# A change to a kernel

A Trainium2 kernel in raw Bass. Each change is traced through the code before it is run; then its result is given, and at the end why.

## The inputs

From the reference program:

~~~python
kernel_name = 'mk_lm_tower_d1_tok_ids1024_r4_1a863f'
~~~

The reference program's inputs, by name, type and shape:

~~~text
x: int32 [4, 512]
L0_tok_v: float32 [512, 1]
L0_tok_Wk: float32 [256, 256]
L0_tok_Wq: float32 [256, 256]
L0_tok_Wv: float32 [256, 256]
L0_attn_qkv_w: float32 [768, 256]
L0_attn_qkv_b: float32 [768]
L0_attn_out_w: float32 [256, 256]
L0_attn_out_b: float32 [256]
L0_ffn_W1: float32 [1024, 256]
L0_ffn_b1: float32 [1024]
L0_ffn_W2: float32 [256, 1024]
L0_ffn_b2: float32 [256]
L0_ffn_scale: float32 []
~~~

## The kernel

This version passes the check below. Parts that the changes do not touch are left out, as marked.

~~~python
from contextlib import ExitStack
from itertools import islice
import numpy as np
import concourse.bass as bass
from concourse import mybir
F32 = mybir.dt.float32
F32R = mybir.dt.float32r
I32 = mybir.dt.int32
ALU = mybir.AluOpType
ACT = mybir.ActivationFunctionType
AX = mybir.AxisListType
P = 128
B, T = 4, 512
D = 256
HID = 1024
HEADS, HD = 16, 16
NT = T // P
ND = D // P
NH = HID // P
GH = 4
NG = HEADS // GH
GR = GH * HD
VW = 32
MAXROW = 96
STK = MAXROW + 2
SLOTS = 3
LEAD = 24
WIDE = 44
GELUS = 4
EPS = 1e-5
PROBS = 3
RING = 2
def tower_kernel(nc, A):
    ctx = ExitStack()
    with ctx:
        def sb(name, shape, dt=F32):
            return ctx.enter_context(nc.sbuf_tensor(name, shape, dt))
        def sem(name):
            return ctx.enter_context(nc.semaphore(name))
# ... lines 40 to 42 left out
        row_id = sb("row_id", [P, ND])
        minus_half = sb("minus_half", [P, NT])
        toep = [sb(f"toep_{c}", [P, T], F32R) for c in "hl"]
        g_mat = [sb(f"g_mat_{c}", [P, ND, D], F32R) for c in "hl"]
# ... lines 47 to 51 left out
        out_bias = sb("out_bias", [P, D])
        b1_col = sb("b1_col", [P, NH])
        b2_row = sb("b2_row", [P, D])
        scale = sb("scale", [P, 1])
# ... lines 56 to 70 left out
        rstd = sb("rstd", [P, NT])
        table_switch = sb("table_switch", [P, 1])
        k_stack = sb("k_stack", [P, SLOTS, GH * T], F32R)
        q_stack = sb("q_stack", [P, SLOTS, GH * T], F32R)
# ... lines 75 to 82 left out
        def cut(pool, at, *shape):
            n = int(np.prod(shape))
            names = " ".join(f"d{i}" for i in range(len(shape)))
            sizes = {f"d{i}": s for i, s in enumerate(shape[1:], 1)}
            v = pool[:, at:at + n]
            return v if len(shape) == 1 else v.rearrange(f"p ({names}) -> p {names}", **sizes)
        mixT = xT
        qgT = [hidT[c][:, 0:ND, :] for c in range(2)]
        ev = cut(pool_a, 2560, NT, 2, D)
        tri = [k * T - P * (k * (k - 1) // 2) for k in range(NT)]
        att = [cut(pool_a, 0, 1280), cut(pool_a, 1280, 1280)]
        w1_now = [cut(pool_a, 0, ND, HID), cut(pool_a, 2048, ND, HID)]
        w2_now = [cut(pool_a, 4096, NH, D), cut(pool_a, 6144, NH, D)]
        probs_ring = probs[:, :].rearrange("p (s h n) -> p s h n", s=PROBS, h=GH)
        w1_full = probs[:, 2048:4096].rearrange("p (j n) -> p j n", j=ND)
        w2_full = probs[:, 4096:6144].rearrange("p (k n) -> p k n", k=NH)
        gelu = probs[:, 0:2048].rearrange("p (k n) -> p k n", k=GELUS)
        wstage = probs[:, :]
        def pb(name, shape):
            return ctx.enter_context(nc.psum_tensor(name, shape, F32))
        bank = [pb(f"bank{n}", [P, T])[:, :] for n in range(8)]
        QG, MIX, EV, ATT, TOK = (0, 1, 2, 3), (0, 1), (2, 3, 0, 1), (2, 3, 0, 1), (2, 3, 0, 1)
        TURN, QK, V = ((2, 3), (4, 5), (2, 3)), (4, 5, 4, 5), (2, 3)
        ODD, SUM, UP = 4, (0, 1, 6, 7), (2, 3, 4, 5)
        def max_bank(n):
            return (4 if n < LEAD else 3) + n % 3
        def scoresT_bank(n):
            return n % 3 if n < WIDE else (2, 0, 1, 3, 5)[(n - WIDE) % 5]
        idx_in = sem("idx_in")
        cols_in = sem("cols_in")
        small_loaded = sem("small_loaded")
        w_loaded = [sem(f"w_loaded{i}") for i in range(4)]
        consts = sem("consts")
        split_h, split_l = sem("split_h"), sem("split_l")
        g_made, g_split_h = sem("g_made"), sem("g_split_h")
        v_set, stacks_set = sem("v_set"), sem("stacks_set")
        idx_ready = sem("idx_ready")
        S = {n: sem(n) for n in (
            "onehot_made", "qg_sum", "mix_sum", "ev_sum", "qg_made", "mix_h", "mix_l", "ev_made",
            "att_sum", "att_masked", "att_h", "att_l", "tok_sum", "tok_made",
            "tok_eps", "tok_rstd", "tok_normed", "h_eps", "h_rstd", "h_normed", "turned", "xT_h", "xT_l", "odd_turned", "odd_made",
            "qk_sum", "qk_h", "qk_l", "v_sum", "v_made",
            "scores", "reduced", "max_turned", "max_h", "max_l",
            "scoresT", "exped", "pv_done", "attT_made", "att_turned", "recip", "att_out",
# ... lines 127 to 133 left out
        def seq_waits(eng, b, ahead=0):
            def wait(name, k):
                eng.wait_ge(S[name], b * COUNT[name] + (ahead * COUNT[name] + k))
            return wait
        COUNT = dict(
            onehot_made=6, qg_sum=4, mix_sum=2, ev_sum=4, qg_made=4, mix_h=2, mix_l=2, ev_made=4,
            att_sum=4, att_masked=4, att_h=4, att_l=4, tok_sum=4, tok_made=4,
            tok_eps=1, tok_rstd=1, tok_normed=4, h_eps=2, h_rstd=2, h_normed=4, turned=6, xT_h=6, xT_l=6, odd_turned=1, odd_made=1,
            qk_sum=4, qk_h=4, qk_l=4, v_sum=2, v_made=4,
            scores=64, reduced=64, max_turned=4, max_h=4, max_l=4,
            scoresT=64, exped=64, pv_done=16, attT_made=4, att_turned=4, recip=4, att_out=4,
# ... lines 145 to 147 left out
        def f32(ap):
            return ap.bitcast(F32)
        SPLITS = [(toep, 0, T, 0), (wvT, T, ND * D, 0), (wqkvT, 1024, ND * 3 * D, 1), (woT, 2560, ND * D, 1)]
        def flat(t):
            v = t[:]
            return v if len(v.shape) == 2 else v.rearrange("p a b -> p (a b)")
        block = ctx.enter_context(nc.Block())
        @block.sync
        def _(sp):
            sp.dma_start(idx_row[:, :], A["idx"][0].partition_broadcast(P)).then_inc(idx_in, 16)
            sp.dma_start(idx_col_i[:, :], A["idx_cols"]).then_inc(cols_in, 16)
            sp.dma_start(wstage[:, 3072:3584].rearrange("p (k n) -> p k n", k=ND),
# ... lines 160 to 176 left out
            sp.wait_ge(S["onehot_made"], ND)
            sp.dma_start(idx_row[:, :], A["idx"][1].partition_broadcast(P)).then_inc(idx_in, 16)
            sp.wait_ge(stacks_set, 2)
            def k_rows(g):
                for slot, part in enumerate((0, 1, 0)):
                    sp.dma_start(f32(k_stack[HD * slot:HD * (slot + 1), g % SLOTS, :]),
                                 f32(qk[part][GR * (g % 2):GR * (g % 2 + 1), 2 + g // 2, :])).then_inc(stack_in[g], 16)
            def q_rows(g):
                for slot, part in enumerate((0, 0, 1)):
                    sp.dma_start(f32(q_stack[HD * slot:HD * (slot + 1), g % SLOTS, :]),
                                 f32(qk[part][GR * (g % 2):GR * (g % 2 + 1), g // 2, :])).then_inc(stack_in[g], 16)
            def first_stacks(wait):
                wait("qk_h", 1)
                wait("qk_l", 1)
                k_rows(0)
                wait("qk_h", 2)
                wait("qk_l", 2)
                q_rows(0)
                k_rows(1)
                q_rows(1)
            first_stacks(seq_waits(sp, 0))
            with sp.Fori(0, B) as b:
                wait = seq_waits(sp, b)
                def stack_max(g):
                    wait("max_h", g + 1)
                    wait("max_l", g + 1)
                    for part in range(2):
                        sp.dma_start(f32(q_stack[MAXROW + part:MAXROW + part + 1, g % SLOTS, :]),
                                     f32(neg_max[part][:, g % 2, :])).then_inc(max_in[g], 16)
                seq_waits(sp, b, 1)("onehot_made", ND)
                sp.dma_start(idx_row[:, :], A["idx"][b + 2].partition_broadcast(P)).then_inc(idx_in, 16)
                wait("qk_h", 4)
                wait("qk_l", 4)
                k_rows(2)
                q_rows(2)
# ... lines 212 to 228 left out
        def _(pool):
            pool.memset(ident[:, :], 0.0).then_inc(consts, 1)
            pool.memset(causal[:, :], 1.0).then_inc(consts, 1)
            pool.memset(minus_half[:, :], -0.5).then_inc(consts, 1)
            pool.iota(iota_free[:, :], [[1, D]], base=0, channel_multiplier=0,
                      allow_small_or_imprecise_dtypes=True).then_inc(consts, 1)
# ... lines 235 to 250 left out
            pool.wait_ge(small_loaded, 16 * 6)
            def inverse_std(wait, norm, part, first, last):
                wait(f"{norm}_eps", part + 1)
                pool.tensor_tensor(rstd[:, first:last], var_eps[:, first:last], minus_half[:, first:last], ALU.pow)\
                    .then_inc(S[f"{norm}_rstd"], 1)
# ... lines 256 to 276 left out
        def _(act):
            for j in range(ND):
                act.wait_ge(g_made, j + 1)
                act.activation(g_mat[0][:, j, :], bank[j][:, 0:D], ACT.Copy).then_inc(g_split_h, 1)
            def tok_operands_high(wait):
                for j in range(ND):
                    for part in range(2):
                        wait("qg_sum", 2 * j + part + 1)
                        act.activation(qgT[part][:, j, :], bank[QG[2 * j + part]], ACT.Copy).then_inc(S["qg_made"], 1)
                for j in range(ND):
                    wait("mix_sum", j + 1)
                    act.activation(mixT[0][:, j, :], bank[MIX[j]], ACT.Copy).then_inc(S["mix_h"], 1)
                for i in range(NT):
                    wait("ev_sum", i + 1)
                    act.activation(ev[:, i, :, :], bank[EV[i]], ACT.Copy).then_inc(S["ev_made"], 1)
                for k in range(NT):
                    wait("att_masked", k + 1)
                    act.activation(att[0][:, tri[k]:tri[k] + T - P * k], bank[ATT[k]][:, P * k:T], ACT.Copy)\
                        .then_inc(S["att_h"], 1)
            def tok_out(wait, i):
                wait("tok_sum", i + 1)
                act.activation(tok[:, i, :], bank[TOK[i]][:, 0:D], ACT.Copy, bias=0.001)\
                    .then_inc(S["tok_made"], 1)
            def turned_high(wait, n, j):
                wait("turned", ND * n + j + 1)
                act.activation(xT[0][:, j, :], bank[TURN[n][j]], ACT.Copy).then_inc(S["xT_h"], 1)
            def qk_high(wait, n):
                f = (2, 0, 3, 1)[n]
                wait("qk_sum", n + 1)
                act.activation(qk[0][:, f, :], bank[QK[n]], ACT.Identity, bias=qk_bias[:, f:f + 1])\
                    .then_inc(S["qk_h"], 1)
            first = seq_waits(act, 0)
            tok_operands_high(first)
            for i in range(NT):
                tok_out(first, i)
            for j in range(ND):
                turned_high(first, 0, j)
            act.wait_ge(small_loaded, 16 * 6)
            for n in range(4):
                qk_high(first, n)
            with act.Fori(0, B) as b:
                wait, wait_next = seq_waits(act, b), seq_waits(act, b, 1)
                def max_high(g):
                    wait("max_turned", g + 1)
                    act.activation(neg_max[0][:, g % 2, :], bank[7][0:GH * NT, 0:P], ACT.Copy, scale=-1.0)\
                        .then_inc(S["max_h"], 1)
                tok_operands_high(wait_next)
# ... lines 324 to 326 left out
                    if i == 0:
                        max_high(0)
                for s in range(NG * NT):
                    g, kb = s // NT, s % NT
                    for i in range(GH):
                        n = GH * s + i
                        wait("scoresT", n + 1)
                        if s >= PROBS and i == 0:
                            wait("pv_done", s - PROBS + 1)
                        act.activation(probs_ring[:, s % PROBS, i, :], bank[scoresT_bank(n)], ACT.Exp,
                                       scale=float(HD) ** -0.5).then_inc(S["exped"], 1)
                        if i == 1 and kb == 2 and g + 1 < NG:
                            max_high(g + 1)
                        if i == 1 and kb == 1 and g >= 1:
                            wait("pv_done", NT * g)
                            act.activation(attT[:, :], bank[6], ACT.Copy).then_inc(S["attT_made"], 1)
                    if s == 12:
                        turned_high(wait, 1, 0)
                act.activation(table_switch[:, 0:1], minus_half[:, 0:1], ACT.Gelu)
                wait("pv_done", NT * NG)
                act.activation(attT[:, :], bank[6], ACT.Copy).then_inc(S["attT_made"], 1)
                turned_high(wait, 1, 1)
                for i in range(4):
                    if i < ND:
                        turned_high(wait, 2, i)
                    wait("w1_made", i + 1)
                    cols = slice(D * i, D * (i + 1))
                    act.activation(w1_now[0][:, :, cols], w1_full[:, :, cols], ACT.Copy).then_inc(S["w1_h"], 1)
                def w2_high(j):
                    wait("w2_made", j + 1)
                    act.activation(w2_now[0][:, j::ND, :], w2_full[:, j::ND, :], ACT.Copy).then_inc(S["w2_h"], 1)
                def hidden_high(k):
                    if k >= RING:
                        wait("hid_used", k - RING + 1)
                    act.wait_ge(S["gelu_made"], b * NH + k + 1)
                    act.activation(hidT[0][:, k % RING, :], gelu[:, k % GELUS, :], ACT.Copy).then_inc(S["hid_h"], 1)
                for k in range(NH):
                    wait("hid_sum", k + 1)
                    if k >= GELUS:
                        wait("hid_l", k - GELUS + 1)
                    act.activation(gelu[:, k % GELUS, :], bank[UP[k % 4]], ACT.Gelu, bias=b1_col[:, k:k + 1])\
                        .then_inc(S["gelu_made"], 1)
                    if k:
                        hidden_high(k - 1)
                    if k < ND:
                        w2_high(k)
                for j in range(ND):
                    turned_high(wait_next, 0, j)
                hidden_high(NH - 1)
                for n in range(4):
                    qk_high(wait_next, n)
                    if n == 1:
                        act.activation(table_switch[:, 0:1], minus_half[:, 0:1], ACT.Exp)
        @block.vector
        def _(dve):
            def one_hot(step, seq):
                if step < ND:
                    dve.tensor_scalar(onehotT[:, step, :], idx_row[:, :],
                                      row_id[:, step:step + 1], None, ALU.is_equal).then_inc(S["onehot_made"], 1)
                else:
                    i = step - ND
                    dve.tensor_scalar(onehot[:, i, :], iota_free[:, :], idx_col[:, bass.ds(seq * NT + i, 1)], None,
                                      ALU.is_equal).then_inc(S["onehot_made"], 1)
            dve.wait_ge(cols_in, 16)
            dve.tensor_copy(idx_col[:, :], idx_col_i[:, :]).then_inc(idx_ready, 1)
            dve.wait_ge(idx_in, 16)
            dve.wait_ge(consts, 7)
            dve.wait_ge(idx_ready, 1)
            for step in range(6):
                one_hot(step, 0)
            def weight_low(n):
                dst, at, width, _ = SPLITS[n]
                dve.wait_ge(split_h, n + 1)
                dve.tensor_tensor(flat(dst[1]), wstage[:, at:at + width], f32(flat(dst[0])), ALU.subtract)\
                    .then_inc(split_l, 1)
            for j in range(ND):
                dve.wait_ge(g_split_h, j + 1)
                dve.tensor_tensor(g_mat[1][:, j, :], bank[j][:, 0:D], f32(g_mat[0][:, j, :]), ALU.subtract)\
                    .then_inc(split_l, 1)
            for n in (0, 1):
                weight_low(n)
            def mix_low(wait, j):
                wait("mix_h", j + 1)
                dve.tensor_tensor(mixT[1][:, j, :], bank[MIX[j]], f32(mixT[0][:, j, :]), ALU.subtract)\
                    .then_inc(S["mix_l"], 1)
            def att_mask(wait, k):
                wait("att_sum", k + 1)
                diag = bank[ATT[k]][:, P * k:P * (k + 1)]
                dve.tensor_tensor(diag, diag, causal[:, :], ALU.mult).then_inc(S["att_masked"], 1)
            def att_low(wait, k):
                wait("att_h", k + 1)
                cols = slice(tri[k], tri[k] + T - P * k)
                dve.tensor_tensor(att[1][:, cols], bank[ATT[k]][:, P * k:T], f32(att[0][:, cols]),
                                  ALU.subtract).then_inc(S["att_l"], 1)
            def row_stats(wait, src, made, i):
                wait(made, i + 1)
                dve.bn_stats(stats[:, i, :], src[:, i, :])
            def variance(norm, first, last):
                dve.drain()
                for i in range(first, last):
                    dve.bn_aggr(mean_var[:, i, :], stats[:, i, :])
                dve.drain()
                dve.tensor_scalar(var_eps[:, first:last], mean_var[:, first:last, 1], EPS, None, ALU.add)\
                    .then_inc(S[f"{norm}_eps"], 1)
            def apply_norm(wait, dst, src, norm, part, first, last):
                wait(f"{norm}_rstd", part + 1)
                for i in range(first, last):
                    dve.tensor_scalar(dst[:, i, :], src[:, i, :], mean_var[:, i, 0:1], rstd[:, i:i + 1],
                                      ALU.subtract, ALU.mult).then_inc(S[f"{norm}_normed"], 1)
            def turned_low(wait, n, j):
                wait("xT_h", ND * n + j + 1)
                dve.tensor_tensor(xT[1][:, j, :], bank[TURN[n][j]], f32(xT[0][:, j, :]),
                                  ALU.subtract).then_inc(S["xT_l"], 1)
            def qk_low(wait, n):
                f = (2, 0, 3, 1)[n]
                wait("qk_h", n + 1)
                dve.scalar_tensor_tensor(out=qk[1][:, f, :], in0=bank[QK[n]],
                                         scalar=qk_bias[:, f:f + 1], in1=f32(qk[0][:, f, :]),
                                         op0=ALU.add, op1=ALU.subtract).then_inc(S["qk_l"], 1)
            def values(wait, i):
                wait("v_sum", i // 2 + 1)
                dve.tensor_tensor(
                    v_ext[:, i, :, 0:HD],
                    bank[V[i // 2]][:, D * (i % 2):D * (i % 2 + 1)].rearrange("p (h d) -> p h d", d=HD),
                    v_bias[:, :].rearrange("p (h d) -> p h d", d=HD), ALU.add).then_inc(S["v_made"], 1)
            first = seq_waits(dve, 0)
            for j in range(ND):
                mix_low(first, j)
            for k in range(NT):
                att_mask(first, k)
                if k:
                    att_low(first, k - 1)
            att_low(first, NT - 1)
            dve.wait_ge(idx_in, 32)
            for step in range(6):
                one_hot(step, 1)
            for i in range(NT):
                row_stats(first, tok, "tok_made", i)
            variance("tok", 0, NT)
            for n in (2, 3):
                weight_low(n)
            apply_norm(first, tok_n, tok, "tok", 0, 0, NT)
            for j in range(ND):
                turned_low(first, 0, j)
            dve.wait_ge(small_loaded, 16 * 6)
            dve.wait_ge(v_set, 1)
            for n in (0, 1):
                qk_low(first, n)
            for i in range(NT):
                values(first, i)
            for n in (2, 3):
                qk_low(first, n)
            with dve.Fori(0, B) as b:
                wait, wait_next = seq_waits(dve, b), seq_waits(dve, b, 1)
                def max_of(n):
                    g = n // (GH * NT)
                    at = n % (GH * NT)
                    wait("scores", n + 1)
                    dve.reduce_max(row_max[:, g % 2, at:at + 1], bank[max_bank(n)], axis=AX.X)\
                        .then_inc(S["reduced"], 1)
                def max_low(g):
                    wait("max_h", g + 1)
                    dve.scalar_tensor_tensor(out=neg_max[1][:, g % 2, :], in0=bank[7][0:GH * NT, 0:P], scalar=-1.0,
                                             in1=f32(neg_max[0][:, g % 2, :]), op0=ALU.mult, op1=ALU.subtract)\
                        .then_inc(S["max_l"], 1)
                def normalise(g):
                    wait("att_turned", g + 1)
                    o = bank[7].rearrange("p (n h w) -> p n h w", n=NT, h=GH)
                    dve.reciprocal(inv_sum[:, :, :], o[:, :, :, HD]).then_inc(S["recip"], 1)
                    wait("recip", g + 1)
                    dve.tensor_tensor(
                        xn[:, :, GR * g:GR * (g + 1)].rearrange("p n (h d) -> p n h d", h=GH), o[:, :, :, 0:HD],
                        inv_sum[:, :, :].unsqueeze(3).broadcast_to([P, NT, GH, HD]), ALU.mult)\
                        .then_inc(S["att_out"], 1)
                MG = GH * NT
                for n in range(4):
                    max_of(n)
                for j in range(ND):
                    max_of(4 + j)
                    mix_low(wait_next, j)
                for n in range(6, 10):
                    max_of(n)
                for k in range(NT):
                    att_mask(wait_next, k)
                    max_of(10 + 2 * k)
                    if k:
                        att_low(wait_next, k - 1)
                    max_of(11 + 2 * k)
                att_low(wait_next, NT - 1)
                for n in range(18, NG * MG):
                    max_of(n)
                    if n % MG == (3 if n < 2 * MG else 2):
                        max_low(n // MG - 1)
                    if n == 3 * MG - 1:
                        normalise(0)
                normalise(1)
                max_low(NG - 1)
                turned_low(wait, 1, 0)
                for i in range(NT):
                    row_stats(wait_next, tok, "tok_made", i)
                variance("tok", 0, NT)
                normalise(2)
                apply_norm(wait_next, tok_n, tok, "tok", 0, 0, NT)
                normalise(3)
                turned_low(wait, 1, 1)
                for i in range(NT):
                    wait("bias_added", i + 1)
                    wait("proj_sum", i + 1)
                    dve.tensor_tensor(h[:, i, :], bank[i][:, 0:D], h[:, i, :], ALU.add).then_inc(S["resid"], 1)
                    if i == 0:
                        row_stats(wait, h, "resid", 0)
                        variance("h", 0, 1)
                for i in range(1, NT):
                    row_stats(wait, h, "resid", i)
                variance("h", 1, NT)
                apply_norm(wait, xn, h, "h", 0, 0, 1)
                wait("odd_turned", 1)
                dve.tensor_scalar(odd_scaled[:, :, :], bank[ODD].rearrange("p (j n) -> p j n", n=P)[:, 0:ND, 2:18:2],
                                  scale[:, 0:1], None, ALU.mult).then_inc(S["odd_made"], 1)
                apply_norm(wait, xn, h, "h", 1, 1, NT)
                wait("odd_made", 1)
                dve.wait_ge(w1_in, b * 16 + 16)
                for i in range(4):
                    wait("bcast", i // 2 + 1)
                    for j in range(ND):
                        last = dve.scalar_tensor_tensor(
                            out=w1_full[:, j, D * i:D * (i + 1)], in0=bank[6 + i // 2][:, D * (i % 2):D * (i % 2 + 1)],
                            scalar=odd_scaled[:, j, i:i + 1], in1=w1_full[:, j, D * i:D * (i + 1)],
                            op0=ALU.mult, op1=ALU.add)
                    last.then_inc(S["w1_made"], 1)
                    if i < ND:
                        turned_low(wait, 2, i)
                def w2_fold(j):
                    for i in range(4):
                        wait("bcast", 2 + i // 2 + 1)
                        last = dve.scalar_tensor_tensor(
                            out=w2_full[:, j::ND, 64 * i:64 * (i + 1)],
                            in0=bank[i // 2][:, D * (i % 2):D * (i % 2 + 1)].rearrange("p (q r) -> p r q", r=4),
                            scalar=odd_scaled[:, j, 4 + i:5 + i], in1=w2_full[:, j::ND, 64 * i:64 * (i + 1)],
                            op0=ALU.mult, op1=ALU.add)
                    last.then_inc(S["w2_made"], 1)
                def w2_low(j):
                    wait("w2_h", j + 1)
                    dve.tensor_tensor(w2_now[1][:, j::ND, :], w2_full[:, j::ND, :], f32(w2_now[0][:, j::ND, :]),
                                      ALU.subtract).then_inc(S["w2_l"], 1)
                dve.wait_ge(w2_in, b * 16 + 16)
                w2_fold(0)
                w2_fold(1)
                w2_low(0)
                dve.wait_ge(idx_in, b * 16 + 48)
                for k in range(NH):
                    if k == 1:
                        w2_low(1)
                    if 2 <= k:
                        one_hot(k - 2, b + 2)
                    if k == NH - 1:
                        for j in range(ND):
                            turned_low(wait_next, 0, j)
                    wait("hid_h", k + 1)
                    if k >= RING:
                        wait("hid_used", k - RING + 1)
                    dve.tensor_tensor(hidT[1][:, k % RING, :], gelu[:, k % GELUS, :], f32(hidT[0][:, k % RING, :]),
                                      ALU.subtract).then_inc(S["hid_l"], 1)
                for n in (0, 1):
                    qk_low(wait_next, n)
                for i in range(NT):
                    values(wait_next, i)
                for i in range(NT):
                    wait("b2_added", i + 1)
                    wait("hid_used", NH)
                    dve.tensor_tensor(h[:, i, :], bank[SUM[i]][:, 0:D], h[:, i, :], ALU.add)\
                        .then_inc(S["out_made"], 1)
                for n in (2, 3):
                    qk_low(wait_next, n)
        @block.tensor
        def _(pe):
            def split_product(out, lhs, rhs, inner):
                passes = [(k, a, c) for k in range(inner) for a, c in ((0, 0), (0, 1), (1, 0))]
                for n, (k, a, c) in enumerate(passes):
                    last = pe.matmul(out, lhs(a, k), rhs(c, k), start=(n == 0), stop=(n == len(passes) - 1))
                return last
            wq = wstage[:, 3072:3584].rearrange("p (k n) -> p k n", k=ND)
            wk = wstage[:, 3584:4096].rearrange("p (k n) -> p k n", k=ND)
            pe.wait_ge(w_loaded[2], 32)
            for j in range(ND):
                for k in range(ND):
                    last = pe.matmul(bank[j][:, 0:D], wq[:, k, P * j:P * (j + 1)], wk[:, k, :],
                                     start=(k == 0), stop=(k == ND - 1))
                last.then_inc(g_made, 1)
            def qg_product(j, part):
                for k in range(ND):
                    last = pe.matmul(bank[QG[2 * j + part]], g_mat[part][:, k, P * j:P * (j + 1)],
                                     onehotT[:, k, :], start=(k == 0), stop=(k == ND - 1))
                last.then_inc(S["qg_sum"], 1)
            def mix_product(wait, j):
                wait("qg_made", j + 1)
                for part in range(2):
                    for k in range(NT):
                        last = pe.matmul(bank[MIX[j]][:, P * k:T], onehot[:, k, P * j:P * (j + 1)],
                                         toep[part][:, 0:T - P * k], start=(part == 0 and k == 0),
                                         stop=(part == 1 and k == NT - 1))
                last.then_inc(S["mix_sum"], 1)
            def ev_product(wait, i):
                if i < 2:
                    wait("qg_made", i + 3)
                else:
                    wait("mix_l", i - 1)
                for part in range(2):
                    for k in range(ND):
                        last = pe.matmul(bank[EV[i]][:, D * part:D * (part + 1)],
                                         onehotT[:, k, P * i:P * (i + 1)], wvT[part][:, k, :],
                                         start=(k == 0), stop=(k == ND - 1))
                last.then_inc(S["ev_sum"], 1)
            def att_product(wait, k):
                wait("ev_made", k + 1)
                wait("mix_l", ND)
                split_product(bank[ATT[k]][:, P * k:T], lambda a, j: mixT[a][:, j, P * k:P * (k + 1)],
                              lambda c, j: qgT[c][:, j, P * k:T], ND).then_inc(S["att_sum"], 1)
            def tok_product(wait, i):
                wait("att_h", i + 1)
                wait("att_l", i + 1)
                split_product(bank[TOK[i]][:, 0:D],
                              lambda a, k: att[a][:, tri[k] + P * (i - k):tri[k] + P * (i - k + 1)],
                              lambda c, k: ev[:, k, c, :], i + 1).then_inc(S["tok_sum"], 1)
            pe.wait_ge(split_l, ND + 2)
            pe.wait_ge(consts, 7)
            first = seq_waits(pe, 0)
            first("onehot_made", 6)
            for j in range(ND):
                for part in range(2):
                    qg_product(j, part)
            for j in range(ND):
                mix_product(first, j)
# ... lines 660 to 664 left out
                tok_product(first, i)
            def turn(n, src, j, wait_block=None):
                for i in range(NT):
                    if wait_block:
                        wait_block(i)
                    last = pe.transpose(bank[TURN[n][j]][:, P * i:P * (i + 1)],
                                        src[:, i, P * j:P * (j + 1)], ident[:, :])
                last.then_inc(S["turned"], 1)
            def value_products():
                for i in range(NT):
                    last = split_product(bank[V[i // 2]][:, D * (i % 2):D * (i % 2 + 1)],
                                         lambda a, k: xT[a][:, k, P * i:P * (i + 1)],
                                         lambda c, k: wqkvT[c][:, k, 2 * D:3 * D], ND)
                    if i % 2:
                        last.then_inc(S["v_sum"], 1)
            def qk_product(wait, n):
                f = (2, 0, 3, 1)[n]
                if n >= 2:
                    wait("qk_l", n - 1)
                split_product(bank[QK[n]], lambda a, k: wqkvT[a][:, k, P * f:P * (f + 1)],
                              lambda c, k: xT[c][:, k, :], ND).then_inc(S["qk_sum"], 1)
            first("tok_normed", NT)
            for j in range(ND):
                turn(0, tok_n, j)
            pe.wait_ge(split_l, ND + len(SPLITS))
            pe.wait_ge(v_set, 2)
            first("xT_h", ND)
            first("xT_l", ND)
            for n in (0, 1):
                qk_product(first, n)
            value_products()
            for n in (2, 3):
                qk_product(first, n)
            with pe.Fori(0, B) as b:
                wait, wait_next = seq_waits(pe, b), seq_waits(pe, b, 1)
                def scores_for_max(n):
                    g, hd, i = n // (GH * NT), n // NT % GH, n % NT
                    if n < 2:
                        wait("qk_l", n + 3)
                    elif n >= 3:
                        wait("reduced", n - 2)
                    if n % (GH * NT) == 0:
                        pe.wait_ge(stack_in[g], b * 96 + 96)
                    at = T * hd
                    pe.matmul(bank[max_bank(n)], q_stack[0:80, g % SLOTS, at + P * i:at + P * (i + 1)],
                              k_stack[0:80, g % SLOTS, at:at + T], start=True, stop=True).then_inc(S["scores"], 1)
                def turn_max(g):
                    wait("reduced", GH * NT * (g + 1))
                    if g == 1:
                        wait("max_l", 1)
                    elif g >= 2:
                        wait("att_out", g - 1)
                    pe.transpose(bank[7][0:GH * NT, 0:P], row_max[:, g % 2, :], ident[:, :])\
                        .then_inc(S["max_turned"], 1)
                def scoresT_block(s, i):
                    g, kb, n = s // NT, s % NT, GH * s + i
                    if kb == 0 and i == 0:
                        pe.wait_ge(max_in[g], b * 32 + 32)
                    if n == 0:
                        wait_next("tok_made", NT)
                    elif n >= 3:
                        wait("exped", n - 2 if n < WIDE + 3 else n - 4)
                    if n == WIDE:
                        wait("reduced", NG * MG)
                    pe.matmul(bank[scoresT_bank(n)], k_stack[0:STK, g % SLOTS, T * i + P * kb:T * i + P * (kb + 1)],
                              q_stack[0:STK, g % SLOTS, T * i:T * (i + 1)], start=True, stop=True)\
                        .then_inc(S["scoresT"], 1)
                def weigh_values(s):
                    g, kb = s // NT, s % NT
                    if s == 0:
                        wait("reduced", LEAD)
                    wait("exped", GH * (s + 1))
                    if kb == 0 and g >= 1:
                        wait("attT_made", g)
                    for i in range(GH):
                        last = pe.matmul(bank[6][VW * i:VW * (i + 1), :], v_ext[:, kb, GH * g + i, :],
                                         probs_ring[:, s % PROBS, i, :], start=(kb == 0), stop=(kb == NT - 1))
                    last.then_inc(S["pv_done"], 1)
                def turn_out(g):
                    wait("attT_made", g + 1)
                    if g + 1 < NG:
                        wait("max_l", g + 2)
                    else:
                        wait("att_out", g)
                    for i in range(NT):
                        last = pe.transpose(bank[7][:, P * i:P * (i + 1)], attT[:, P * i:P * (i + 1)], ident[:, :])
                    last.then_inc(S["att_turned"], 1)
                MG = GH * NT
                left = iter(range(NG * MG))
                def more_scores(count):
                    for n in islice(left, count):
                        scores_for_max(n)
                wait_next("onehot_made", 6)
                wait("v_made", NT)
                for j in range(ND):
                    for part in range(2):
                        qg_product(j, part)
                        more_scores(1)
                for j in range(ND):
                    mix_product(wait_next, j)
                    more_scores(1)
                for i in range(NT):
                    ev_product(wait_next, i)
                    more_scores(1)
                for k in range(NT):
                    att_product(wait_next, k)
                    more_scores(2)
                for i in range(NT):
                    tok_product(wait_next, i)
                    more_scores(1 if i < 2 else 2)
                    if i == 0:
                        turn_max(0)
                for s in range(NG * NT):
                    g, kb = s // NT, s % NT
                    for i in range(GH):
                        scoresT_block(s, i)
                        more_scores(1)
                        if i == 1 and kb == 2 and g + 1 < NG:
                            turn_max(g + 1)
                    if kb == 1 and g >= 1:
                        turn_out(g - 1)
                    if s:
# ... lines 787 to 791 left out
                def project(k, i):
                    for n, (a, c) in enumerate(((0, 0), (0, 1), (1, 0))):
                        last = pe.matmul(bank[i][:, 0:D], xT[a][:, k, P * i:P * (i + 1)], woT[c][:, k, :],
                                         start=(k == 0 and n == 0), stop=(k == ND - 1 and n == 2))
                    return last
                wait("xT_h", ND + 1)
# ... lines 798 to 808 left out
                for j in range(ND):
                    last = pe.transpose(bank[ODD][:, P * j:P * (j + 1)], xn[:, 0, P * j:P * (j + 1)], ident[:, :])
                last.then_inc(S["odd_turned"], 1)
                def broadcast(n):
                    for i in range(2):
                        token = 2 * (2 * n + i) + 1
                        last = pe.matmul(bank[(6, 7, 0, 1)[n]][:, D * i:D * (i + 1)],
                                         ident[:, token:token + 1].broadcast_to([P, P]), xn[:, 0, :],
                                         start=True, stop=True)
                    last.then_inc(S["bcast"], 1)
# ... lines 819 to 826 left out
                def up(k):
                    if k % 2 == 0:
                        wait("w1_h", k // 2 + 1)
                        wait("w1_l", k // 2 + 1)
                    if k >= 4:
                        wait("gelu_made", k - 3)
                    split_product(bank[UP[k % 4]], lambda a, j: w1_now[a][:, j, P * k:P * (k + 1)],
                                  lambda c, j: xT[c][:, j, :], ND).then_inc(S["hid_sum"], 1)
                AHEAD = 4
                for k in range(AHEAD):
                    up(k)
                for k in range(NH):
                    if k < ND:
                        wait("w2_h", k + 1)
# ... lines 841 to 843 left out
                    for i in range(NT):
                        for n, (a, c) in enumerate(((0, 0), (0, 1), (1, 0))):
                            last = pe.matmul(bank[SUM[i]][:, 0:D],
                                             hidT[a][:, k % RING, P * i:P * (i + 1)], w2_now[c][:, k, :],
                                             start=(k == 0 and n == 0), stop=(k == NH - 1 and n == 2))
# ... lines 849 to 856 left out
                    if k == 5:
                        wait("gelu_made", NH)
                        wait_next("xT_h", ND)
                        wait_next("xT_l", ND)
# ... lines 861 to 884 left out
def kernel(**inputs):
# ... lines 886 to 892 left out
    for name, a in laid.items():
        a = np.ascontiguousarray(a)
        arrays[f"in_{name}_dram"] = a
        A[name] = nc.dram_tensor(f"in_{name}_dram", a.shape, mybir.dt.from_np(a.dtype), kind="ExternalInput").ap()
    A["out"] = nc.dram_tensor("out_dram", (B, T, D), F32, kind="ExternalOutput").ap()
# ... lines 898 to 901 left out
~~~

## The check

Each version is built for the chip and then run in the instruction-level simulator with its race detector on. The run must end, and the outputs must be finite and agree with the reference within bounds. A version can fail by a data race, a semaphore race, a deadlock, NaN or inf, wrong values, a read of memory that it has not written, or a refusal by the build. The simulator fills memory that was never written with NaN and refuses most reads of bytes that still belong to an earlier tile.

## Change 1, to the kernel above

~~~diff
--- before.py
+++ after.py
@@ -102,7 +102,7 @@
             return ctx.enter_context(nc.psum_tensor(name, shape, F32))
         bank = [pb(f"bank{n}", [P, T])[:, :] for n in range(8)]
         QG, MIX, EV, ATT, TOK = (0, 1, 2, 3), (0, 1), (2, 3, 0, 1), (2, 3, 0, 1), (2, 3, 0, 1)
-        TURN, QK, V = ((2, 3), (4, 5), (2, 3)), (4, 5, 4, 5), (2, 3)
+        TURN, QK, V = ((2, 3), (4, 5), (2, 3)), (4, 5, 2, 3), (2, 3)
         ODD, SUM, UP = 4, (0, 1, 6, 7), (2, 3, 4, 5)
         def max_bank(n):
             return (4 if n < LEAD else 3) + n % 3
@@ -342,13 +342,14 @@
                             act.activation(attT[:, :], bank[6], ACT.Copy).then_inc(S["attT_made"], 1)
                     if s == 12:
                         turned_high(wait, 1, 0)
-                act.activation(table_switch[:, 0:1], minus_half[:, 0:1], ACT.Gelu)
                 wait("pv_done", NT * NG)
                 act.activation(attT[:, :], bank[6], ACT.Copy).then_inc(S["attT_made"], 1)
+                act.activation(table_switch[:, 0:1], minus_half[:, 0:1], ACT.Gelu)
                 turned_high(wait, 1, 1)
                 for i in range(4):
-                    if i < ND:
-                        turned_high(wait, 2, i)
+                    if i == 2:
+                        for j in range(ND):
+                            turned_high(wait, 2, j)
                     wait("w1_made", i + 1)
                     cols = slice(D * i, D * (i + 1))
                     act.activation(w1_now[0][:, :, cols], w1_full[:, :, cols], ACT.Copy).then_inc(S["w1_h"], 1)
@@ -366,12 +367,13 @@
                         wait("hid_l", k - GELUS + 1)
                     act.activation(gelu[:, k % GELUS, :], bank[UP[k % 4]], ACT.Gelu, bias=b1_col[:, k:k + 1])\
                         .then_inc(S["gelu_made"], 1)
+                    if k == NH - 1:
+                        for j in range(ND):
+                            turned_high(wait_next, 0, j)
                     if k:
                         hidden_high(k - 1)
                     if k < ND:
                         w2_high(k)
-                for j in range(ND):
-                    turned_high(wait_next, 0, j)
                 hidden_high(NH - 1)
                 for n in range(4):
                     qk_high(wait_next, n)
@@ -457,14 +459,10 @@
                 if k:
                     att_low(first, k - 1)
             att_low(first, NT - 1)
-            dve.wait_ge(idx_in, 32)
-            for step in range(6):
-                one_hot(step, 1)
             for i in range(NT):
                 row_stats(first, tok, "tok_made", i)
             variance("tok", 0, NT)
-            for n in (2, 3):
-                weight_low(n)
+            weight_low(2)
             apply_norm(first, tok_n, tok, "tok", 0, 0, NT)
             for j in range(ND):
                 turned_low(first, 0, j)
@@ -476,6 +474,10 @@
                 values(first, i)
             for n in (2, 3):
                 qk_low(first, n)
+            weight_low(3)
+            dve.wait_ge(idx_in, 32)
+            for step in range(6):
+                one_hot(step, 1)
             with dve.Fori(0, B) as b:
                 wait, wait_next = seq_waits(dve, b), seq_waits(dve, b, 1)
                 def max_of(n):
@@ -515,7 +517,7 @@
                 att_low(wait_next, NT - 1)
                 for n in range(18, NG * MG):
                     max_of(n)
-                    if n % MG == (3 if n < 2 * MG else 2):
+                    if n % MG == (1 if n < 2 * MG else 2) and n > MG:
                         max_low(n // MG - 1)
                     if n == 3 * MG - 1:
                         normalise(0)
@@ -554,8 +556,8 @@
                             scalar=odd_scaled[:, j, i:i + 1], in1=w1_full[:, j, D * i:D * (i + 1)],
                             op0=ALU.mult, op1=ALU.add)
                     last.then_inc(S["w1_made"], 1)
-                    if i < ND:
-                        turned_low(wait, 2, i)
+                for j in range(ND):
+                    turned_low(wait, 2, j)
                 def w2_fold(j):
                     for i in range(4):
                         wait("bcast", 2 + i // 2 + 1)
@@ -579,7 +581,7 @@
                         w2_low(1)
                     if 2 <= k:
                         one_hot(k - 2, b + 2)
-                    if k == NH - 1:
+                    if k == NH - 2:
                         for j in range(ND):
                             turned_low(wait_next, 0, j)
                     wait("hid_h", k + 1)
@@ -680,13 +682,13 @@
             def qk_product(wait, n):
                 f = (2, 0, 3, 1)[n]
                 if n >= 2:
-                    wait("qk_l", n - 1)
+                    wait("v_made", 2 * n - 2)
                 split_product(bank[QK[n]], lambda a, k: wqkvT[a][:, k, P * f:P * (f + 1)],
                               lambda c, k: xT[c][:, k, :], ND).then_inc(S["qk_sum"], 1)
             first("tok_normed", NT)
             for j in range(ND):
                 turn(0, tok_n, j)
-            pe.wait_ge(split_l, ND + len(SPLITS))
+            pe.wait_ge(split_l, ND + 3)
             pe.wait_ge(v_set, 2)
             first("xT_h", ND)
             first("xT_l", ND)
@@ -695,13 +697,12 @@
             value_products()
             for n in (2, 3):
                 qk_product(first, n)
+            pe.wait_ge(split_l, ND + len(SPLITS))
             with pe.Fori(0, B) as b:
                 wait, wait_next = seq_waits(pe, b), seq_waits(pe, b, 1)
                 def scores_for_max(n):
                     g, hd, i = n // (GH * NT), n // NT % GH, n % NT
-                    if n < 2:
-                        wait("qk_l", n + 3)
-                    elif n >= 3:
+                    if n >= 3:
                         wait("reduced", n - 2)
                     if n % (GH * NT) == 0:
                         pe.wait_ge(stack_in[g], b * 96 + 96)
@@ -755,9 +756,10 @@
                     for n in islice(left, count):
                         scores_for_max(n)
                 wait_next("onehot_made", 6)
-                wait("v_made", NT)
                 for j in range(ND):
                     for part in range(2):
+                        if j:
+                            wait("qk_l", 3 + part)
                         qg_product(j, part)
                         more_scores(1)
                 for j in range(ND):
~~~

### Trace

1. The hunks, in order.
 - QK: banks for n=2,3 go from 4,5 to 2,3, which V, TURN[0], UP, QG, EV, ATT and TOK also use.
 - ACT: the Gelu `table_switch` moves after the last `attT` copy. `turned_high(wait, 2, j)` moves to i==2. `turned_high(wait_next, 0, j)` moves to k==NH-1, before `hidden_high(6)`.
 - DVE preamble: `one_hot(step, 1)` with its `idx_in` wait and `weight_low(3)` move behind `qk_low(3)`.
 - DVE loop: the `max_low` condition becomes `n % MG == (1 if n < 2 * MG else 2) and n > MG`.
 - DVE: `turned_low(wait, 2, j)` moves after all four w1 folds, and `turned_low(wait_next, 0, j)` moves from k==7 to k==6.
 - PE: `qk_product` waits `v_made` 2n-2. The `split_l` wait is divided into ND+3 and ND+4. `scores_for_max` loses its `qk_l` wait and the top of the loop loses `v_made`. `qg_product` with j=1 gains `qk_l` 3+part.

2. Does qk_product overwrite values in banks 2,3? For n=2 the wait is `v_made` 2, so `values` 0 and 1, both reading V[0]=bank 2, are done. For n=3 the wait is `v_made` 4, which covers bank 3. In the preamble `value_products()` precedes both on PE, and DVE runs `values` before `qk_low(2)`, so no cycle arises there. The loop placement of products 2 and 3 falls in left-out lines.

3. Who protects banks 2,3 when the next loop pass begins? `qg_product(1, part)` writes bank 2 then bank 3, after `qk_l` 3 then 4. `qk_low` waits `qk_h` n+1 first, so both readers are finished. Closed by `wait("qk_l", 3 + part)`.

4. Are banks 4,5 free for scores 0 and 1? They now hold QK n=0,1. Score 0 waits `stack_in[0]` at b*96+96, and for the first pass that needs `q_rows(0)`, issued after `wait("qk_l", 2)`. Score 1 follows on PE. The refill for later passes is in left-out lines.
 The dropped `v_made` wait is implied for `weigh_values`: PE has already waited `v_made` 4 in `qk_product(3)`.

5. Does the late `weight_low(3)` race with reuse of `wstage`? It reads columns 2560 to 3071 of `probs`. Exp writes those only in slot 1, after scoresT matmuls that PE issues past `split_l` ND+4=6. DVE alone shows increments of `split_l` (two g, then 0,1,2,3), so ND+3=5 means wqkvT is split. Ordered.

6. Does the late `one_hot(step, 1)` starve a waiter? It needs `idx_in` 32. Sync issues that DMA after `onehot_made` 2, before the stacks. PE waits `onehot_made` 12 at the top of its loop, and DVE reaches it with nothing from that loop required. The reads of the old one-hots ended before `att_sum` 4. It closes.

7. Do the turned moves form a cycle? `turned_high(wait, 2, ·)` now follows w1 chunks 0 and 1. Those need `w1_made` 1 and 2, and the DVE folds no longer have a turned wait between them. `turned_low(wait, 2, ·)` waits only for `xT_h`.
 For the next sequence, ACT writes xT[0] after gelu(7), hence after `hid_sum` 8, when every up product has read xT. DVE writes xT[1] after `xT_h`. PE's k==5 block waits for the result. It needs hid 5 at most, and DVE does hid_low(5) before k==6. No cycle appears in the printed lines.
 Moving `table_switch` touches only its own byte column on the same ACT queue.

8. Now the `max_low` condition, by hand, with MG=16 and `for n in range(18, NG * MG)`, n=18..63.
 - Old: n<32 needed n%16==3, so n=19 called `max_low(0)`. Above that, n=34 called `max_low(1)` and n=50 `max_low(2)`. `max_low(NG - 1)` follows the loop. Four increments, matching COUNT max_l=4.
 - New: n<32 needs n%16==1. The candidates are 1 and 17; 17 passes `n > MG` but lies below 18. n=18 has remainder 2 and n=31 has 15, so nothing matches. At n=33 the required remainder is 2. n=34 and n=50 still match.
 So `max_low(0)` would have to be called elsewhere.

9. Is it? Score 17 is handled in the att part as `max_of(11 + 2 * k)` with k=3. That part calls only `att_mask`, `max_of` and `att_low`. The DVE block is printed without gaps, and the diff adds no call there. `max_low(0)` is never issued, so each pass has three `max_l` increments.

10. Who needs the first one, at b=0? `stack_max(0)` on sync does `wait("max_h", 1)` and `wait("max_l", 1)` before its DMAs increment `max_in[0]`. PE's `scoresT_block(0, 0)` does `pe.wait_ge(max_in[g], b * 32 + 32)`. So PE stands at 32 until `max_l` reaches 1.

11. Can DVE reach its first `max_l` increment, at n=34, meanwhile? It needs `scores` 35. Scores issued by PE before that scoresT block: 4 with qg, 2 with mix, 4 with ev, 8 with att, and 1+1+2+2=6 with tok, a total of 24. DVE finishes `max_of(23)` and halts in `max_of(24)` on `scores` 25. Score 24 is issued by `more_scores(1)` only after `scoresT_block(0, 0)`, and PE is in order.
 The cycle is: PE waits `max_in[0]`, sync waits `max_l` 1, DVE waits `scores` 25, PE. Even past that, `max_low(1)` would wait `max_h` 2, which ACT makes at s=2 after scoresT matmuls PE has not issued. Nothing else increments `max_l` in the printed code, and the left-out sync lines cannot lift the waits inside `stack_max`.

12. Weighing. Bank reuse, the split order and the turned moves close as far as printed. The lost `max_low(0)` stops the first loop pass on every schedule, before any output is stored from a completed pass. The forecast is a hang in the first trip of the loop, with PE, sync and DVE waiting on one another.

Verdict before the run: it deadlocks (chance of passing: 2 in 100).

### Result

The version deadlocked.

~~~text
DeadlockException: Deadlock detected!
simulate(): machine quiescent with 8 timeline(s) still parked — deadlock:
  Core 0: DVE waits for PE, PE waits for SP, SP waits for DVE.
  The program has branches, so an instruction said to be still to come may never run.
  Core 0: DVE is stuck at I-1078 (TensorReduce, kernel.py:487): scores (Sem145) is 24 and must be >= 25. PE I-1706 (Matmult, kernel.py:710) adds 1 on each pass of its loop, and PE is stuck in that loop at I-1939; 63 more instructions would add to it.
  Core 0: PE is stuck at I-1939 (EventSemaphore, just before kernel.py:730): max_in0 (Sem178) is 0 and must be >= 32. SP I-119 (DMACopy, kernel.py:204) would add 16, but SP is stuck at it; 1 more instruction would add to it.
  Core 0: SP is stuck at I-119 (DMACopy, kernel.py:204): max_l (Sem149) is 0 and must be >= 1. DVE I-1122 (TensorScalarPtr, kernel.py:491) would add 1, but comes 22 instructions after I-1078, where DVE is stuck; 2 more instructions would add to it.
  Core 0: ACT is stuck at I-414 (Activation, kernel.py:336): scoresT (Sem150) is 0 and must be >= 1. PE I-1940 (Matmult, kernel.py:730) would add 1, but comes 1 instruction after I-1939, where PE is stuck; 63 more instructions would add to it.
  Core 0: PL is stuck at I-264 (TensorTensor, kernel.py:254): tok_eps (Sem129) is 1 and must be >= 2. DVE I-1277 (TensorScalarPtr, kernel.py:431) would add 1, but comes 102 instructions after I-1078, where DVE is stuck.
~~~

## Trying a fix

Steps 8 to 11 found this: `max_l` stays 0, SP parks in `stack_max(0)`, PE at `max_in0` 0 of 32, DVE at `scores` 24 of 25. The condition must match once below 32 inside the loop. Remainder 2 gives 18, 34 and 50, keeping `max_low(0)` earlier than before.

~~~diff
--- before.py
+++ after.py
@@ -518,5 +518,5 @@
                 for n in range(18, NG * MG):
                     max_of(n)
-                    if n % MG == (1 if n < 2 * MG else 2) and n > MG:
+                    if n % MG == 2:
                         max_low(n // MG - 1)
                     if n == 3 * MG - 1:
~~~

`max_low(0)` now follows `max_of(18)`. It waits `max_h` 1, which needs `turn_max(0)`; PE reaches that after score 18 and waits only `reduced` 16, so no cycle forms. Each pass makes four `max_l` increments. The risk is a fault the hang hid: the dropped `qk_l` wait on score 0 also ordered `qg_product(0, 1)` in bank 1 behind `out_made`, and whether left-out lines guard that bank is unknown. That weighs moderately. Chance of passing: 74 in 100.

The patched version passed the check.

The run confirms that one `max_low(0)` in the loop ends the deadlock, in the simulator; the patched version was not run on a chip. The patch cures the fault and gives up only the call point at 17. "The condition must match once below 32" is too strong: by the printed waits, one call between `att_low(wait_next, NT - 1)` and the loop would also serve. A call ahead of the last `att_mask` would not, since ACT passes `att_masked` 4 before it reaches `max_high(0)`. No race on bank 1 was reported; no run tested the other hunks alone.

## Why change 1 failed

A call chosen by a condition is made only for indices that the loop visits, and its increments have to add up to the count that the waits use. The vector loop starts at 18, and the new condition admits only 17 below 32. Before the change, remainder 3 admitted 19, whose score PE issues ahead of `scoresT_block(0, 0)`.

By the code's own waits a chip would hang too (not run): every printed instruction that would add to `max_l` stands behind DVE's wait for `scores`, and the Trainium skill's page on debugging hangs names unsatisfiable semaphore waits as a cause.

The trace in hindsight. The forecast was right. Steps 8 and 9 decided it by running the condition over n=18..63 and finding no other `max_low(0)`. Step 11 counted the scores and named the cycle that the message reports. Steps 2, 4 and 7 rested partly on left-out lines: the loop placement of QK products 2 and 3, the later `stack_in` refills and the PE side of the turned moves. The deadlock in the first pass tests none of those later places. The patched version keeps these edits and passed the check, which settles the doubts for the simulator only.

To carry over. When a modulo condition that triggers a semaphore-incrementing call is moved earlier, list the indices it admits within the loop's actual range and compare the number of calls with the count the waits use. An index consumed before the range starts loses its call.
